# A change to a kernel

A Trainium2 kernel in raw Bass. Each change is traced through the code before it is run; then its result is given, and at the end why.

## The inputs

From the reference program:

~~~python
kernel_name = 'mk_seq_preln_d1_jaxref_r8_d16aee'
_drawn_inputs = setup_inputs
def setup_inputs(seed: int=0):
    np.random.seed(seed)
    _w = jnp.asarray
    def _L0_attn_setup():
        import jax, jax.numpy as jnp
        import numpy as np
        LN_EPS = 1e-05
        def _phi(x):
            return jax.nn.elu(x) + 1.0
        key = jax.random.key(seed)
        ks = jax.random.split(key, 5)
        B, N, D = (4, 1024, 128)
        s = 1.0 / np.sqrt(D)
        return {'H': jax.random.normal(ks[0], (B, N, D), dtype=jnp.float32), 'W_qkv': jax.random.normal(ks[1], (3 * D, D), dtype=jnp.float32) * s, 'b_qkv': jax.random.normal(ks[2], (3 * D,), dtype=jnp.float32) * 0.01, 'W_proj': jax.random.normal(ks[3], (D, D), dtype=jnp.float32) * s, 'b_proj': jax.random.normal(ks[4], (D,), dtype=jnp.float32) * 0.01, 'gamma': jnp.ones((D,), dtype=jnp.float32), 'beta': jnp.zeros((D,), dtype=jnp.float32)}
    _L0_attn_in = _L0_attn_setup()
    def _L0_ffn_setup():
        import jax, jax.numpy as jnp
        import numpy as np
        D_MODEL = 128
        HIDDEN = 512
        N_EXPERTS = 8
        TOP_K = 2
        key = jax.random.key(seed)
        k_x, k_r, k_w1, k_w2 = jax.random.split(key, 4)
        x = jax.random.normal(k_x, (2, 128, D_MODEL), dtype=jnp.float32)
        Wr = jax.random.normal(k_r, (D_MODEL, N_EXPERTS), dtype=jnp.float32) * 0.02
        W1 = jax.random.normal(k_w1, (N_EXPERTS, D_MODEL, HIDDEN), dtype=jnp.float32) * 0.02
        W2 = jax.random.normal(k_w2, (N_EXPERTS, HIDDEN, D_MODEL), dtype=jnp.float32) * 0.02
        return {'x': x, 'Wr': Wr, 'W1': W1, 'W2': W2}
    _L0_ffn_in = _L0_ffn_setup()
    _d = {'L0_attn_H': _L0_attn_in['H'], 'L0_attn_W_qkv': _L0_attn_in['W_qkv'], 'L0_attn_b_qkv': _L0_attn_in['b_qkv'], 'L0_attn_W_proj': _L0_attn_in['W_proj'], 'L0_attn_b_proj': _L0_attn_in['b_proj'], 'L0_attn_gamma': _L0_attn_in['gamma'], 'L0_attn_beta': _L0_attn_in['beta'], 'L0_ffn_Wr': _L0_ffn_in['Wr'], 'L0_ffn_W1': _L0_ffn_in['W1'], 'L0_ffn_W2': _L0_ffn_in['W2']}
    _x0 = _d['L0_attn_H']
    _d['L0_attn_H'] = jax.random.normal(jax.random.fold_in(jax.random.key(seed), 1), (16, 256, 128), dtype=_x0.dtype)
    del _x0
    return _d
def setup_inputs(seed=0):
    import zlib
    import numpy as np
    out = dict(_drawn_inputs(seed))
    spreads = {'L0_attn_gamma': (1.0, 0.2), 'L0_attn_beta': (0.0, 0.1)}
    factors = {'L0_ffn_Wr': 4.756, 'L0_ffn_W1': 4.547, 'L0_ffn_W2': 4.492}
    for name, (base, spread) in spreads.items():
        noise = np.random.default_rng([zlib.crc32(name.encode()), seed]).standard_normal(out[name].shape)
        drawn = base * np.exp(spread * noise) if base else spread * noise
        out[name] = jnp.asarray(drawn.astype(out[name].dtype))
    for name, factor in factors.items():
        out[name] = (out[name] * factor).astype(out[name].dtype)
    return out
~~~

## The kernel

This version passes the check below. Parts that the changes do not touch are left out, as marked.

~~~python
from contextlib import ExitStack
import concourse.bass as bass
from concourse import mybir
ALU = mybir.AluOpType
ACT = mybir.ActivationFunctionType
AX = mybir.AxisListType
F32 = mybir.dt.float32
F16 = mybir.dt.float16
BF16 = mybir.dt.bfloat16
I32 = mybir.dt.int32
P = 128
LN_EPS = 1e-5
DEN_MIN = 1e-6
NEG_HUGE = -3.0e38
# ... lines 15 to 18 left out
        self.least = unroll * (j if isinstance(j, int) else j_min) + c
    def slot(self, k):
        return self.c % k
# ... lines 22 to 25 left out
def build(nc, x, wqkv_t, b_all, wproj_t, gamma, beta, w_router, w1, w2, out):
    D = wproj_t.shape[0]
    TOK = x.shape[0] * x.shape[1] * x.shape[2] // D
    E = w_router.shape[1]
    HID = w1.shape[1] // E
    HEADS = 16
    HD = D // HEADS
    CH = HID // P
    TB = 2
    SEQ = TB * P
    NB = TOK // SEQ
    VW = D + HEADS
    UB = 4
    PT = 2 * TB
    REGION = TOK + P
    ROW = D + 4
# ... lines 42 to 45 left out
    assert D == P and NB % UB == 0 and HID % P == 0
    R = SEQ // HEADS
    assert R == HEADS == 16
    rows_dram = nc.dram_tensor("expert_rows", [E * REGION, ROW], F32, kind="Internal").ap()
    with ExitStack() as ctx:
        def sb(name, shape, dt=F32):
            return ctx.enter_context(nc.sbuf_tensor(name, shape, dt))
# ... lines 53 to 55 left out
            return ctx.enter_context(nc.semaphore(name))
        wqkv = sb("wqkv", [P, 3 * D])
        wproj = sb("wproj", [P, D])
        wproj_mean = sb("wproj_mean", [P, 1])
        wproj2 = sb("wproj2", [P, 2, D])
        wr = sb("wr", [P, E])
        wr_c = sb("wr_c", [P, E])
        w1_sb = sb("w1_sb", [P, E * HID])
# ... lines 64 to 69 stand in the diff
        bias_s = sb("bias_s", [P, 5 * D])
        bias3 = sb("bias3", [P, 5 * D], BF16)
        bias_h = sb("bias_h", [P, 5 * D], BF16)
        bias_m = sb("bias_m", [P, 5 * D], BF16)
        ones_b = sb("ones_b", [P, 4 * P], BF16)
        ones_h = sb("ones_h", [P, P], F16)
        before = sb("before", [P, P], F16)
        ident = sb("ident", [P, P])
# ... lines 78 to 80 left out
        first_key = sb("first_key", [P, PT, E])
# ... lines 82 to 87 left out
        pad_rows = sb("pad_rows", [P, ROW])
        x_sb = sb("x_sb", [P, NB, SEQ])
        stat1 = sb("stat1", [P, 2, TB, 6])
        moments = sb("moments", [P, 2, 3, TB, 2])
        nb1 = sb("nb1", [P, 2, TB])
        rp1 = sb("rp1", [P, 2, TB])
        xn = sb("xn", [P, 2, TB, D])
        xx = sb("xx", [P, 2, TB, D])
# ... lines 96 to 101 stand in the diff
        v_sb = sb("v_sb", [P, 2, TB, VW])
        kv_sb = sb("kv_sb", [P, 2, VW])
        den = sb("den", [P, 2, TB, HEADS])
        rden = sb("rden", [P, 2, TB, HEADS])
        attn = sb("attn", [P, 2, HD, 2 * HEADS])
        regrouped = sb("regrouped", [P, 2, TB, HD, R])
        attnT = sb("attnT", [P, 2, SEQ])
        x1T = sb("x1T", [P, 2, SEQ])
        squares = sb("squares", [P, 2, TB, D], BF16)
        rows = sb("rows", [P, UB, TB, ROW])
        stat3 = sb("stat3", [P, 2, TB, 6])
        logits = sb("logits", [P, PT, E])
        top1 = sb("top1", [P, PT])
        is_top = sb("is_top", [P, PT, E])
        key = sb("key", [P, PT, E])
        top_key = sb("top_key", [P, PT])
        chosen = sb("chosen", [P, PT, E], F16)
        rest = sb("rest", [P, PT, E])
        top2 = sb("top2", [P, PT])
        diff = sb("diff", [P, PT])
        gap = sb("gap", [P, PT])
        exp_gap = sb("exp_gap", [P, PT])
        gate_den = sb("gate_den", [P, PT])
        n_chosen = sb("n_chosen", [P, E])
        seen = sb("seen", [P, E], F16)
        pos_sel = sb("pos_sel", [P, PT, E])
        pos = sb("pos", [P, 2, PT], I32)
# ... lines 129 to 149 left out
        bank = [ps(f"bank{i}", [P, 512]) for i in range(8)]
        xnT_ps = bank[0][:, 0:SEQ]
        attnT_ps = bank[1][:, 0:SEQ]
        x1T_ps = bank[1][:, SEQ:2 * SEQ]
        sum_ps = bank[2][:, 0:VW]
        q_ps = bank[3][:, 0:SEQ]
        kv_ps = bank[4][:, :].rearrange("p (t c) -> p t c", t=TB)
        num_ps = bank[5][:, 0:TB * VW].rearrange("p (t c) -> p t c", t=TB)
        proj_ps = [bank[6 + h][:, :].rearrange("p (t k c) -> p t k c", t=TB, k=2) for h in range(2)]
        logit_ps = bank[2][:, 256:256 + PT * E].rearrange("p (t e) -> p t e", t=PT)
        rank_ps = bank[2][:, 320:320 + PT * E].rearrange("p (t e) -> p t e", t=PT)
        count_ps = bank[2][:, 384:384 + E]
        wr_mean_ps = bank[7][:, 0:E]
        got_ps = [bank[0 + h][:, 0:P] for h in range(2)]
# ... lines 164 to 170 stand in the diff
            "xn_done", "xx_done", "resid_done", "xnT_in_ps", "xnT_done", "q_in_ps", "kv_in_ps",
            "expk_done", "v_done", "expq_done", "phik_done", "phiq_done", "sum_in_ps",
            "kvsum_done", "num_in_ps", "den_done", "rden_done", "attn_done", "regrouped_done",
            "attnT_in_ps", "attnT_done", "proj_in_ps", "moments2_done", "x1_done", "x1T_in_ps",
            "x1T_done", "stats3_done", "row_tail_done",
            "logits_in_ps", "logits_read", "top1_done", "is_top_done", "key_done",
            "top_key_done", "chosen_done", "rest_done", "top2_done", "diff_done", "gap_done",
            "exp_gap_done", "gate_den_done", "n_chosen_done", "ranks_in_ps", "pos_sel_done",
            "seen_done", "pos_done", "counts_in_ps", "table_step", "table_done",
# ... lines 180 to 182 left out
        rows_free = [sem(f"rows_free{h}") for h in range(UB)]
        got_in = [sem(f"got_in{h}") for h in range(UT)]
        out_done = [sem(f"out_done{h}") for h in range(UT)]
        BUSY_AT_START, BUSY_AT_END, BUSY_BETWEEN = 12, 8, 11
        X_CHUNKS = [(0, 1), (1, 2), (2, 4), (4, NB)]
        def pass_1(eng, step):
            def peeled(s):
                def at(lag):
                    return Item(UB, (s - lag) // UB, (s - lag) % UB) if 0 <= s - lag < NB else None
                step(s, at)
            first = 2 * UB
            for s in range(first):
                peeled(s)
            with eng.Fori(first // UB, NB // UB) as j:
                for u in range(UB):
                    step(u, lambda lag: Item(UB, j, u - lag, first // UB))
# ... lines 199 to 224 left out
        def _(sp):
# ... lines 226 to 229 left out
            sp.dma_start(wqkv[:, :], wqkv_t).then_inc(S["weights_in"], 16)
            load_x(1)
            load_x(2)
            sp.dma_start(wproj[:, :], wproj_t).then_inc(S["weights_in"], 16)
            sp.dma_start(wr[:, :], w_router).then_inc(S["weights_in"], 16)
            load_x(3)
            sp.dma_start(w1_sb[:, :], w1).then_inc(S["ffn_in"], 16)
            sp.dma_start(w2_sb[:, :], w2).then_inc(S["ffn_in"], 16)
            sp.wait_ge(S["table_done"], 1)
            for h in range(UB):
                sp.wait_ge(rows_free[h], 16 * (1 + TB * (NB // UB)))
            def step(at):
                t = at(0)
                if t is not None:
                    row = sp.value_load(tile_row[0:1, bass.ds(t.n, 1)], min_val=0, max_val=E * REGION - P)
# ... lines 245 to 252 left out
        def _(pool):
# ... lines 254 to 256 left out
            g.iota(pad_rows[:, TOKEN:TOKEN + 1].bitcast(I32), pattern=[[1, 1]], base=TOK,
                   channel_multiplier=1).then_inc(S["pool_const"], 1)
            g.memset(neg_half[:, :], -0.5)
            g.memset(averaging[:, :], 1.0 / P)
            g.memset(ident[:, :], 0.0).then_inc(S["mask_step"], 1)
            pool.wait_ge(S["mask_step"], 2)
            g.affine_select(out=ident[:, :], in_=ident[:, :], compare_op=ALU.not_equal, fill=1.0,
                            base=0, pattern=[[-1, P]], channel_multiplier=1).then_inc(S["pool_const"], 1)
# ... lines 265 to 271 left out
            for m, pat in parts:
                g.affine_select(out=m, in_=m, compare_op=ALU.is_ge, fill=0.0, base=HD - 1,
                                pattern=[[-a, n] for a, n in pat], channel_multiplier=-1)\
                 .then_inc(S["pool_const"], 1)
            def more_constants():
# ... lines 277 to 295 left out
                g.iota(tile_end[:, :], pattern=[[P, NT]], base=P, channel_multiplier=0,
                       allow_small_or_imprecise_dtypes=True).then_inc(S["pool_const"], 1)
# ... lines 298 to 302 left out
            def scatter(b, last, tile):
                g.indirect_dma_start(
# ... lines 305 to 308 left out
                 .then_inc(rows_free[(b.c - (not last)) % UB], 16)
# ... lines 310 to 319 left out
            def step(u, at):
                b1, b2, b5, b6, b7, b8 = at(1), at(2), at(5), at(6), at(7), at(8)
# ... lines 322 to 324 left out
                if lo < hi:
                    pool.wait_ge(S["eps_added"], u_count(b1, b5, b6))
# ... lines 327 to 332 left out
                if b6 is not None:
                    if b6.least == 0:
                        pool.wait_ge(S["pool_const"], 5)
                    g.tensor_copy(rows[:, b6.slot(UB), :, TOKEN].bitcast(I32),
                                  token_no[:, bass.ds(TB * b6.n, TB)])
                    pool.wait_ge(S["rstd_done"], u_count(b1, b5, b6))
# ... lines 339 to 343 left out
                if b2 is not None:
                    h = b2.slot(2)
                    if b2.least == 0:
                        pool.wait_ge(S["affine_in"], 32)
                    pool.wait_ge(S["xx_done"], b2.n + 1)
# ... lines 349 to 363 left out
        def _(pe):
            t_ = nc.tensor
            def keep_busy(n, out):
                for _ in range(n):
                    t_.matmul(out, ones_b[:, 0:P], ones_b[:, :], start=True, stop=True)
            pe.wait_ge(S["ones_ready"], 1)
            keep_busy(BUSY_AT_START, bank[5][:, :])
            pe.wait_ge(S["pool_const"], 2)
            def step(u, at):
                b1, b2, b3, b4, b5, b6 = at(1), at(2), at(3), at(4), at(5), at(6)
                closes = b6 is not None and b6.c % 2 == 1
                n = pair(b6) if closes else None
                if b3 is not None:
                    h = b3.slot(2)
                    pe.wait_ge(S["phik_done"], b3.n + 1)
                    pe.wait_ge(S["v_done"], b3.n + 1)
                    if closes:
                        pe.wait_ge(S["logits_read"], n + 1)
                    for t in range(TB):
                        mm = t_.matmul(sum_ps, phi_k[:, h, t, :], v_sb[:, h, t, :],
                                       start=t == 0, stop=t == TB - 1)
                    mm.then_inc(S["sum_in_ps"], 1)
                if b2 is not None:
# ... lines 387 to 393 stand in the diff
                        mm = t_.matmul(kv_ps[:, t, :], xnT[:, h, P * t:P * t + P], wqkv[:, D:3 * D],
                                       start=False, stop=True)
                    mm.then_inc(S["kv_in_ps"], 1)
                if b4 is not None:
                    h = b4.slot(2)
                    pe.wait_ge(S["regrouped_done"], b4.n + 1)
                    for t in range(TB):
# ... lines 401 to 434 stand in the diff
                              start=True, stop=False)
                    for t in range(PT - 1):
                        t_.matmul(rank_ps[:, t + 1:PT, :], ones_h[:, :],
                                  chosen[:, t:t + 1, :].to_broadcast([P, PT - 1 - t, E]),
# ... lines 439 to 444 stand in the diff
                    if b4.least == 0:
                        pe.wait_ge(S["proj_const"], 2)
                        pe.wait_ge(S["router_const"], 1)
                    for t in range(TB):
                        t_.matmul(proj_ps[h][:, t, :, :], ones_b[:, 0:P], bias3[:, 3 * D:5 * D],
                                  start=True, stop=False)
                        mm = t_.matmul(proj_ps[h][:, t, :, :], attnT[:, h, P * t:P * t + P], wproj2[:, :, :],
                                       start=False, stop=True)
                    mm.then_inc(S["proj_in_ps"], 1)
                if b5 is not None:
                    h = b5.slot(2)
                    pe.wait_ge(S["x1T_done"], b5.n + 1)
                    if closes:
                        pe.wait_ge(S["pos_sel_done"], n + 1)
                    for t in range(TB):
                        mm = t_.matmul(logit_ps[:, TB * h + t, :], x1T[:, h, P * t:P * t + P], wr_c[:, :],
                                       start=True, stop=True)
                    mm.then_inc(S["logits_in_ps"], 1)
                if b1 is not None:
                    h = b1.slot(2)
                    pe.wait_ge(S["xn_done"], b1.n + 1)
                    for t in range(TB):
                        mm = t_.transpose(xnT_ps[:, P * t:P * t + P], xn[:, h, t, :], ident[:, :])
                    mm.then_inc(S["xnT_in_ps"], 1)
                    if b1.least == 0:
                        pe.wait_ge(S["weights_in"], 48)
                        t_.matmul(wr_mean_ps, averaging[:, :], wr[:, :], start=True, stop=True)\
                          .then_inc(S["router_mean_in_ps"], 1)
            pass_1(pe, step)
            pe.wait_ge(S["seen_done"], NB // 2)
            pe.wait_ge(S["pos_sel_done"], NB // 2)
            t_.matmul(count_ps, ones_h[:, :], seen[:, :], start=True, stop=True).then_inc(S["counts_in_ps"], 1)
            pe.wait_ge(S["ffn_in"], 32)
            pe.wait_ge(S["table_done"], 1)
            keep_busy(BUSY_BETWEEN, bank[7][:, :])
            def step(at):
                t3, t4, t5 = at(3), at(4), at(5)
                if t3 is not None:
                    h = t3.slot(2)
                    pe.wait_ge(S["got_n_done"], t3.n + 1)
                    t_.transpose(got_ps[h], got_n[:, h, :], ident[:, :]).then_inc(S["got_in_ps"], 1)
                if t4 is not None:
# ... lines 487 to 489 left out
                    for c in range(CH):
                        mm = t_.matmul(hid_ps[h][:, c, :], w1_tile[:, h, P * c:P * c + P], got_T[:, h, :],
                                       start=True, stop=True)
                    mm.then_inc(S["hid_in_ps"], 1)
                if t5 is not None:
# ... lines 495 to 497 left out
                    if t5.least >= 2:
                        pe.wait_ge(S["done_ready"], t5.n - 1)
                    for c in range(CH):
                        mm = t_.matmul(y_ps[h], hid[:, h, c, :], w2_sb[:, bass.ds(expert * HID + P * c, P)],
                                       start=c == 0, stop=c == CH - 1)
                    mm.then_inc(S["y_in_ps"], 1)
            pass_2(pe, step)
        @block.scalar
# ... lines 506 to 511 stand in the diff
                b1, b2, b4, b5, b6 = at(1), at(2), at(4), at(5), at(6)
                if b2 is not None:
                    h = b2.slot(2)
                    for t in range(TB):
# ... lines 516 to 533 stand in the diff
                if b1 is not None:
                    h = b1.slot(2)
                    act.wait_ge(S["nb1_done"], b1.n + 1)
                    for t in range(TB):
                        i = a.activation(xn[:, h, t, :], x_tile(b1, t), ACT.Identity,
                                         bias=nb1[:, h, t:t + 1], scale=moments[:, u % 2, 0, t, 1:2])
                    i.then_inc(S["xn_done"], 1)
                if b6 is not None and b6.c % 2 == 1:
                    act.wait_ge(S["gap_done"], pair(b6) + 1)
                    a.activation(exp_gap[:, :], gap[:, :], ACT.Exp).then_inc(S["exp_gap_done"], 1)
                if b4 is not None:
                    h = b4.slot(2)
                    act.wait_ge(S["proj_in_ps"], b4.n + 1)
                    for t in range(TB):
                        i = a.activation(squares[:, h, t, :], proj_ps[h][:, t, 0, :], ACT.Square, scale=D ** -0.5,
                                         accum_out=moments[:, (u + 1) % 2, 1, t, 1:2])
                    i.then_inc(S["moments2_done"], 1)
                if b1 is not None:
                    act.wait_ge(S["xnT_in_ps"], b1.n + 1)
                    a.copy(xnT[:, b1.slot(2), :], xnT_ps).then_inc(S["xnT_done"], 1)
            pass_1(act, step)
            def step(at):
# ... lines 556 to 560 left out
                if t3 is not None:
                    h = t3.slot(2)
                    act.wait_ge(S["got_in_ps"], t3.n + 1)
                    a.copy(got_T[:, h, :], got_ps[h]).then_inc(S["got_T_done"], 1)
            pass_2(act, step)
        @block.vector
        def _(dve):
            v = nc.vector
            v.memset(bias3[:, :], 0.0).then_inc(S["bias_step"], 1)
            v.memset(ones_b[:, :], 1.0).then_inc(S["ones_ready"], 1)
            v.memset(ones_h[:, :], 1.0)
            v.memset(v_sb[:, :, :, D:VW], 1.0)
            ROWS = slice(0, 65)
            def split_high(lo, hi, name, at_step):
                v.tensor_copy(bias_h[ROWS, lo:hi], bias_f[ROWS, lo:hi]).then_inc(S[name], 1)
                dve.wait_ge(S[name], at_step + 1)
                v.tensor_tensor(bias_r[ROWS, lo:hi], bias_f[ROWS, lo:hi], bias_h[ROWS, lo:hi], ALU.subtract)\
                 .then_inc(S[name], 1)
            def split_low(lo, hi, name, at_step, ready, by):
                dve.wait_ge(S[name], at_step + 2)
                v.tensor_copy(bias_m[64:65, lo:hi], bias_r[64:65, lo:hi]).then_inc(S[name], 1)
                v.tensor_copy(bias3[0:1, lo:hi], bias_h[0:1, lo:hi])
                dve.wait_ge(S[name], at_step + 3)
                v.tensor_tensor(bias_s[64:65, lo:hi], bias_r[64:65, lo:hi], bias_m[64:65, lo:hi], ALU.subtract)\
                 .then_inc(S[name], 1)
                v.tensor_copy(bias3[32:33, lo:hi], bias_r[32:33, lo:hi])
                dve.wait_ge(S[name], at_step + 4)
                v.tensor_copy(bias3[64:65, lo:hi], bias_s[64:65, lo:hi]).then_inc(S[ready], by)
# ... lines 589 to 599 stand in the diff
                v.tensor_reduce(wproj_mean[:, :], wproj[:, :], AX.X, ALU.add)
                v.tensor_reduce(bias_mean[ROWS, :], bias_f[ROWS, 3 * D:4 * D], AX.X, ALU.add).then_inc(S["proj_step"], 1)
                dve.wait_ge(S["router_mean_in_ps"], 1)
                v.tensor_tensor(wr_c[:, :], wr[:, :], wr_mean_ps, ALU.subtract).then_inc(S["router_const"], 1)
            def finish_projection():
                dve.wait_ge(S["proj_step"], 1)
                v.tensor_scalar_mul(wproj_mean[:, :], wproj_mean[:, :], 1.0 / D)
                v.tensor_scalar_mul(bias_mean[ROWS, :], bias_mean[ROWS, :], 1.0 / D).then_inc(S["proj_step"], 1)
                dve.wait_ge(S["proj_step"], 2)
                v.scalar_tensor_tensor(bias_f[ROWS, 4 * D:5 * D], bias_f[ROWS, 3 * D:4 * D],
                                       bias_mean[ROWS, 0:1], gamma_b[ROWS, :], ALU.subtract, ALU.mult)
                v.tensor_scalar(bias_f[ROWS, 3 * D:4 * D], bias_f[ROWS, 3 * D:4 * D],
                                bias_mean[ROWS, 0:1], None, ALU.subtract).then_inc(S["proj_step"], 1)
                v.tensor_scalar(wproj2[:, 0, :], wproj[:, :], wproj_mean[:, 0:1], None, ALU.subtract)
                v.scalar_tensor_tensor(wproj2[:, 1, :], wproj[:, :], wproj_mean[:, 0:1], gamma_b[:, :],
                                       ALU.subtract, ALU.mult).then_inc(S["proj_const"], 1)
            def split_projection_bias():
                dve.wait_ge(S["proj_step"], 3)
                split_high(3 * D, 5 * D, "proj_step", 3)
                split_low(3 * D, 5 * D, "proj_step", 3, "proj_const", 1)
            def stats(tag, b, out_stat, src):
                for t in range(TB):
                    i = v.bn_stats(out_stat[:, b.slot(2), t, :], src(t))
                i.then_inc(S[f"stats{tag}_done"], 1)
            def aggregate(tag, b, out_mv, stat):
                dve.wait_ge(S[f"stats{tag}_done"], b.n + 1)
                dve.sem_inc(S["passed_gate"], 1)
                for t in range(TB):
                    i = v.bn_aggr(out_mv(t), stat[:, b.slot(2), t, :])
                i.then_inc(S[f"moments{tag}_done"], 1)
            def per_expert(a):
                return a[:, :].unsqueeze(2).to_broadcast([P, PT, E])
            def coefficients(u, b1, b5, b6):
                h = b1.slot(2)
                dve.wait_ge(S["rstd_done"], u_count(b1, b5, b6))
                v.scalar_tensor_tensor(nb1[:, h, :], moments[:, u % 2, 0, :, 0], -1.0,
                                       moments[:, u % 2, 0, :, 1], ALU.mult, ALU.mult)
                v.tensor_scalar_add(rp1[:, h, :], moments[:, u % 2, 0, :, 1], 1.0).then_inc(S["nb1_done"], 1)
            def step(u, at):
                b0, b1, b2, b3, b4, b5, b6 = at(0), at(1), at(2), at(3), at(4), at(5), at(6)
                closes = b6 is not None and b6.c % 2 == 1
                n = pair(b6) if closes else None
                half = (b6.c // 2) % 2 if closes else None
                if closes:
                    dve.wait_ge(S["logits_in_ps"], b6.n + 1)
                    v.tensor_copy(logits[:, :, :], logit_ps).then_inc(S["logits_read"], 1)
                if closes:
                    dve.wait_ge(S["logits_read"], n + 1)
                    v.tensor_reduce(top1[:, :], logits[:, :, :], AX.X, ALU.max).then_inc(S["top1_done"], 1)
                lo, hi = span(b1, b5, b6)
                if lo < hi:
                    if b1 is not None:
                        dve.wait_ge(S["moments1_done"], b1.n + 1)
                    if b5 is not None:
                        dve.wait_ge(S["moments2_done"], b5.n + 1)
                    if b6 is not None:
                        dve.wait_ge(S["moments3_done"], b6.n + 1)
                    w = moments[:, u % 2, lo:hi, :, 1]
# ... lines 658 to 663 stand in the diff
                    v.tensor_tensor(attn[:, h, :, :].rearrange("p d (t g) -> p t g d", t=TB),
                                    num_ps[:, :, 0:D].rearrange("p t (g d) -> p t g d", g=HEADS),
# ... lines 666 to 685 stand in the diff
                        dve.wait_ge(S["pool_const"], 4)
                    dve.wait_ge(S["sum_in_ps"], b3.n + 1)
                    v.tensor_tensor(kv_sb[:, h, :], sum_ps, head_mask[:, :], ALU.mult)\
                     .then_inc(S["kvsum_done"], 1)
                if closes:
                    dve.wait_ge(S["key_done"], n + 1)
                    v.tensor_reduce(top_key[:, :], key[:, :, :], AX.X, ALU.max).then_inc(S["top_key_done"], 1)
                if b0 is not None:
                    if isinstance(b0.n, int):
                        for c, (first, _) in enumerate(X_CHUNKS):
                            if b0.n == first:
                                dve.wait_ge(x_in[c], 16)
                    stats(1, b0, stat1, lambda t: x_tile(b0, t))
                if b1 is not None and b5 is None:
                    coefficients(u, b1, b5, b6)
                    if b1.least == 0:
                        finish_biases()
                    if b1.least == 1:
                        prepare_projection()
                    if b1.least == 2:
                        split_projection_bias()
                if closes:
# ... lines 708 to 717 stand in the diff
                    dve.wait_ge(rows_free[b5.slot(UB)], 16 * (1 + TB * b5.round()))
                    for t in range(TB):
                        i = v.scalar_tensor_tensor(rows[:, b5.slot(UB), t, 0:D], proj_ps[b5.slot(2)][:, t, 1, :],
# ... lines 721 to 752 stand in the diff
                    v.tensor_tensor(gap[:, :].rearrange("p (b t) -> p b t", b=2),
                                    diff[:, :].rearrange("p (b t) -> p b t", b=2),
                                    rows[:, 2 * half:2 * half + 2, :, RSTD], ALU.mult).then_inc(S["gap_done"], 1)
                if b2 is not None:
                    h = b2.slot(2)
# ... lines 758 to 792 stand in the diff
                count[0] += 1
                ins.then_inc(S["table_step"], 1)
                dve.wait_ge(S["table_step"], count[0])
            v.memset(reached[:, :, 0:1], 1.0)
            dve.wait_ge(S["counts_in_ps"], 1)
            link(v.tensor_tensor(n_tok[:, :], count_ps, region_base[:, :], ALU.subtract))
            link(v.tensor_tensor(over[:, :, :], n_tok[:, :].unsqueeze(2).to_broadcast([P, E, TOK // P]),
                                 step_128[:, :, :], ALU.is_gt))
            link(v.tensor_reduce(n_tiles[:, :], over[:, :, :], AX.X, ALU.add))
            link(v.tensor_tensor(tiles_m[:, :, :], n_tiles[:, :].unsqueeze(1).to_broadcast([P, E, E]),
                                 upto[:, :, :], ALU.mult))
            link(v.tensor_reduce(tiles_upto[:, :], tiles_m[:, :, :], AX.X, ALU.add))
            v.tensor_tensor(reached[:, :, 1:E + 1], tile_no[:, :].unsqueeze(2).to_broadcast([P, NT, E]),
                            tiles_upto[:, :].unsqueeze(1).to_broadcast([P, NT, E]), ALU.is_ge)
            link(v.tensor_tensor(tiles_before[:, :], tiles_upto[:, :], n_tiles[:, :], ALU.subtract))
            v.tensor_tensor(mine[:, :, :], reached[:, :, 0:E], reached[:, :, 1:E + 1], ALU.subtract)
            link(v.scalar_tensor_tensor(row_base[:, :], tiles_before[:, :], float(P), count_ps, ALU.mult, ALU.add))
            link(v.tensor_tensor(row_of[:, :, :], row_base[:, :].unsqueeze(1).to_broadcast([P, NT, E]),
                                 tile_end[:, :].unsqueeze(2).to_broadcast([P, NT, E]), ALU.subtract))
            v.tensor_reduce(passed[:, :], reached[:, :, 1:E + 1], AX.X, ALU.add)
            link(v.tensor_tensor(row_sel[:, :, :], row_of[:, :, :], mine[:, :, :], ALU.mult))
            v.tensor_scalar_min(tile_expert[:, :], passed[:, :], float(E - 1))
            with nc.allow_low_precision("row numbers are whole and below 2^24"):
                v.tensor_reduce(tile_row[:, :], row_sel[:, :, :], AX.X, ALU.add).then_inc(S["table_done"], 1)
            dve.wait_ge(S["table_done"], 1)
            dve.wait_ge(S["ffn_in"], 32)
            def step(at):
# ... lines 820 to 827 left out
                if t2 is not None:
# ... lines 829 to 833 left out
                    v.tensor_scalar(got_n[:, h, :], got[:, s, 0:D], got[:, s, MEAN:MEAN + 1],
                                    got[:, s, RSTD:RSTD + 1], ALU.subtract, ALU.mult).then_inc(S["got_n_done"], 1)
                if t5 is not None:
# ... lines 837 to 842 left out
                    v.scalar_tensor_tensor(done[:, s, :], y_ps[h], got[:, s, GATE:GATE + 1], got[:, s, 0:D],
                                           ALU.mult, ALU.add).then_inc(S["done_ready"], 1)
            pass_2(dve, step)
def kernel(L0_attn_H, L0_attn_W_qkv, L0_attn_b_qkv, L0_attn_W_proj, L0_attn_b_proj, L0_attn_gamma,
# ... lines 847 to 851 left out
    B, N, D = H.shape
    W1, W2 = np.asarray(L0_ffn_W1), np.asarray(L0_ffn_W2)
    E, _, HID = W1.shape
    bias = np.concatenate([np.asarray(L0_attn_b_qkv), np.asarray(L0_attn_b_proj)])
# ... lines 856 to 876 left out
~~~

## The check

Each version is built for the chip and then run in the instruction-level simulator with its race detector on. The run must end, and the outputs must be finite and agree with the reference within bounds. A version can fail by a data race, a semaphore race, a deadlock, NaN or inf, wrong values, a read of memory that it has not written, or a refusal by the build. The simulator fills memory that was never written with NaN and refuses most reads of bytes that still belong to an earlier tile.

## Change 1, to the kernel above

~~~diff
--- before.py
+++ after.py
@@ -64,6 +64,7 @@
         w2_sb = sb("w2_sb", [P, E * HID])
         gamma_b = sb("gamma_b", [P, D])
         beta_b = sb("beta_b", [P, D])
+        bias_q = sb("bias_q", [P, 2])
         bias_f = sb("bias_f", [P, 5 * D])
         bias_mean = sb("bias_mean", [P, 1])
         bias_r = sb("bias_r", [P, 5 * D])
@@ -96,6 +97,7 @@
         resid = sb("resid", [P, UB, TB, D])
         xnT = sb("xnT", [P, 2, SEQ])
         exp_q = sb("exp_q", [P, 2, SEQ])
+        one_q = sb("one_q", [P, 2, SEQ])
         exp_k = sb("exp_k", [P, 2, TB, D])
         phi_q = sb("phi_q", [P, 2, SEQ])
         phi_k = sb("phi_k", [P, 2, TB, D])
@@ -164,7 +166,7 @@
         hid_ps = [bank[2 + h][:, :].rearrange("p (c t) -> p c t", c=CH) for h in range(2)]
         y_ps = [bank[4 + h][:, 0:D] for h in range(2)]
         S = {n: sem(n) for n in (
-            "weights_in", "bias_in", "affine_in", "ffn_in",
+            "weights_in", "bias_in", "bq_in", "bq_ready", "affine_in", "ffn_in",
             "pool_const", "ones_ready", "dve_const", "bias_step", "proj_step", "proj_const", "router_mean_in_ps",
             "router_const", "mask_step",
             "stats1_done", "moments1_done", "moments3_done", "eps_added", "rstd_done", "nb1_done",
@@ -387,7 +389,7 @@
                     h = b2.slot(2)
                     if b2.least == 0:
                         pe.wait_ge(S["weights_in"], 16)
-                        pe.wait_ge(S["dve_const"], 2)
+                        pe.wait_ge(S["dve_const"], 1)
                     pe.wait_ge(S["xnT_done"], b2.n + 1)
                     for t in range(TB):
                         t_.matmul(kv_ps[:, t, :], ones_b[:, 0:P], bias3[:, D:3 * D], start=True, stop=False)
@@ -401,34 +403,18 @@
                         mm = t_.transpose(attnT_ps[:, P * t:P * t + P],
                                           regrouped[:, h, t, :, :].rearrange("p d r -> p (d r)"), ident[:, :])
                     mm.then_inc(S["attnT_in_ps"], 1)
-                if b3 is not None:
-                    h = b3.slot(2)
-                    pe.wait_ge(S["kvsum_done"], b3.n + 1)
-                    pe.wait_ge(S["phiq_done"], b3.n + 1)
-                    for t in range(TB):
-                        mm = t_.matmul(num_ps[:, t, :], phi_q[:, h, P * t:P * t + P], kv_sb[:, h, :],
-                                       start=True, stop=True)
-                    mm.then_inc(S["num_in_ps"], 1)
                 if b2 is not None:
                     h = b2.slot(2)
                     if b2.least >= 1:
-                        pe.wait_ge(S["phiq_done"], b2.n)
-                    t_.matmul(q_ps, bias3[:, 0:D], ones_b[:, 0:SEQ], start=True, stop=False)
-                    t_.matmul(q_ps, wqkv[:, 0:D], xnT[:, h, :], start=False, stop=True)\
+                        pe.wait_ge(S["expq_done"], b2.n)
+                    t_.matmul(q_ps, wqkv[:, 0:D], xnT[:, h, :], start=True, stop=True)\
                       .then_inc(S["q_in_ps"], 1)
-                if b4 is None and b5 is not None:
-                    keep_busy(BUSY_AT_END, bank[5][:, :])
-                if b5 is not None:
-                    pe.wait_ge(S["x1_done"], b5.n + 1)
-                    if b4 is not None:
-                        pe.wait_ge(S["attnT_done"], b4.n + 1)
-                    for t in range(TB):
-                        mm = t_.transpose(x1T_ps[:, P * t:P * t + P], rows[:, b5.slot(UB), t, 0:D], ident[:, :])
-                    mm.then_inc(S["x1T_in_ps"], 1)
                 if closes:
                     if b6.least == 1:
                         pe.wait_ge(S["pool_const"], 5)
                     pe.wait_ge(S["chosen_done"], n + 1)
+                    if b3 is not None:
+                        pe.wait_ge(S["kvsum_done"], b3.n + 1)
                     if b6.least >= 2:
                         pe.wait_ge(S["seen_done"], n)
                     t_.matmul(rank_ps, ones_h[:, :], seen[:, :].unsqueeze(1).to_broadcast([P, PT, E]),
@@ -439,6 +425,23 @@
                                   start=False, stop=False)
                     t_.matmul(rank_ps, before[:, :], chosen[:, :, :], start=False, stop=True)\
                       .then_inc(S["ranks_in_ps"], 1)
+                if b3 is not None:
+                    h = b3.slot(2)
+                    pe.wait_ge(S["kvsum_done"], b3.n + 1)
+                    pe.wait_ge(S["phiq_done"], b3.n + 1)
+                    for t in range(TB):
+                        mm = t_.matmul(num_ps[:, t, :], phi_q[:, h, P * t:P * t + P], kv_sb[:, h, :],
+                                       start=True, stop=True)
+                    mm.then_inc(S["num_in_ps"], 1)
+                if b4 is None and b5 is not None:
+                    keep_busy(BUSY_AT_END, bank[5][:, :])
+                if b5 is not None:
+                    pe.wait_ge(S["x1_done"], b5.n + 1)
+                    if b4 is not None:
+                        pe.wait_ge(S["attnT_done"], b4.n + 1)
+                    for t in range(TB):
+                        mm = t_.transpose(x1T_ps[:, P * t:P * t + P], rows[:, b5.slot(UB), t, 0:D], ident[:, :])
+                    mm.then_inc(S["x1T_in_ps"], 1)
                 if b4 is not None:
                     h = b4.slot(2)
                     pe.wait_ge(S["attnT_done"], b4.n + 1)
@@ -506,6 +509,7 @@
         def _(act):
             a = nc.scalar
             act.dma_start(bias_f[0:65, 0:4 * D], b_all.partition_broadcast(65)).then_inc(S["bias_in"], 16)
+            act.dma_start(bias_q[:, 0:1], b_all[0:D].rearrange("(c a) -> c a", a=1)).then_inc(S["bq_in"], 16)
             act.dma_start(gamma_b[:, :], gamma.partition_broadcast(P)).then_inc(S["affine_in"], 16)
             act.dma_start(beta_b[:, :], beta.partition_broadcast(P)).then_inc(S["affine_in"], 16)
             def step(u, at):
@@ -516,18 +520,21 @@
                         i = a.activation(xx[:, h, t, :], x_tile(b2, t), ACT.Identity,
                                          bias=nb1[:, h, t:t + 1], scale=rp1[:, h, t:t + 1])
                     i.then_inc(S["xx_done"], 1)
+                if b4 is not None:
+                    act.wait_ge(S["attnT_in_ps"], b4.n + 1)
+                    a.copy(attnT[:, b4.slot(2), :], attnT_ps).then_inc(S["attnT_done"], 1)
                 if b2 is not None:
                     h = b2.slot(2)
                     act.wait_ge(S["kv_in_ps"], b2.n + 1)
                     a.copy(v_sb[:, h, :, 0:D], kv_ps[:, :, D:2 * D]).then_inc(S["v_done"], 1)
                     a.activation(exp_k[:, h, :, :], kv_ps[:, :, 0:D], ACT.Exp, bias=-1.0).then_inc(S["expk_done"], 1)
-                if b4 is not None:
-                    act.wait_ge(S["attnT_in_ps"], b4.n + 1)
-                    a.copy(attnT[:, b4.slot(2), :], attnT_ps).then_inc(S["attnT_done"], 1)
                 if b2 is not None:
                     h = b2.slot(2)
                     act.wait_ge(S["q_in_ps"], b2.n + 1)
-                    a.activation(exp_q[:, h, :], q_ps, ACT.Exp, bias=-1.0).then_inc(S["expq_done"], 1)
+                    if b2.least == 0:
+                        act.wait_ge(S["bq_ready"], 1)
+                    a.activation(one_q[:, h, :], q_ps, ACT.Identity, bias=bias_q[:, 1:2])
+                    a.activation(exp_q[:, h, :], q_ps, ACT.Exp, bias=bias_q[:, 0:1]).then_inc(S["expq_done"], 1)
                 if b5 is not None:
                     act.wait_ge(S["x1T_in_ps"], b5.n + 1)
                     a.copy(x1T[:, b5.slot(2), :], x1T_ps).then_inc(S["x1T_done"], 1)
@@ -589,11 +596,13 @@
             def prepare_biases():
                 dve.wait_ge(S["bias_in"], 16)
                 dve.wait_ge(S["bias_step"], 1)
-                v.tensor_scalar_add(bias_f[ROWS, 0:2 * D], bias_f[ROWS, 0:2 * D], 1.0).then_inc(S["bias_step"], 1)
+                v.tensor_scalar_add(bias_f[ROWS, D:2 * D], bias_f[ROWS, D:2 * D], 1.0).then_inc(S["bias_step"], 1)
                 dve.wait_ge(S["bias_step"], 2)
-                split_high(0, 3 * D, "bias_step", 2)
+                split_high(D, 3 * D, "bias_step", 2)
             def finish_biases():
-                split_low(0, 3 * D, "bias_step", 2, "dve_const", 2)
+                split_low(D, 3 * D, "bias_step", 2, "dve_const", 1)
+                dve.wait_ge(S["bq_in"], 16)
+                v.tensor_scalar_add(bias_q[:, 1:2], bias_q[:, 0:1], 1.0).then_inc(S["bq_ready"], 1)
             def prepare_projection():
                 dve.wait_ge(S["affine_in"], 32)
                 dve.wait_ge(S["weights_in"], 48)
@@ -658,6 +667,10 @@
                     v.tensor_scalar_add(w, w, LN_EPS).then_inc(S["eps_added"], 1)
                 if b1 is not None and b1.least == 0:
                     prepare_biases()
+                if closes:
+                    dve.wait_ge(S["top1_done"], n + 1)
+                    v.tensor_tensor(is_top[:, :, :], logits[:, :, :], per_expert(top1), ALU.is_equal)\
+                     .then_inc(S["is_top_done"], 1)
                 if b4 is not None:
                     h = b4.slot(2)
                     dve.wait_ge(S["rden_done"], b4.n + 1)
@@ -666,20 +679,16 @@
                                     rden[:, h, :, :].unsqueeze(3).to_broadcast([P, TB, HEADS, HD]),
                                     ALU.mult).then_inc(S["attn_done"], 1)
                 if closes:
-                    dve.wait_ge(S["top1_done"], n + 1)
-                    v.tensor_tensor(is_top[:, :, :], logits[:, :, :], per_expert(top1), ALU.is_equal)\
-                     .then_inc(S["is_top_done"], 1)
+                    if b6.least == 1:
+                        dve.wait_ge(S["pool_const"], 5)
+                    dve.wait_ge(S["is_top_done"], n + 1)
+                    v.tensor_tensor(key[:, :, :], is_top[:, :, :], first_key[:, :, :], ALU.mult)\
+                     .then_inc(S["key_done"], 1)
                 if b4 is not None:
                     h = b4.slot(2)
                     dve.wait_ge(S["attn_done"], b4.n + 1)
                     v.transpose(regrouped[:, h, :, :, :].rearrange("p a d r -> p d a r"),
                                 attn[:, h, :, :]).then_inc(S["regrouped_done"], 1)
-                if closes:
-                    if b6.least == 1:
-                        dve.wait_ge(S["pool_const"], 5)
-                    dve.wait_ge(S["is_top_done"], n + 1)
-                    v.tensor_tensor(key[:, :, :], is_top[:, :, :], first_key[:, :, :], ALU.mult)\
-                     .then_inc(S["key_done"], 1)
                 if b3 is not None:
                     h = b3.slot(2)
                     if b3.least == 0:
@@ -708,10 +717,6 @@
                     dve.wait_ge(S["top_key_done"], n + 1)
                     v.tensor_tensor(chosen[:, :, :], key[:, :, :], per_expert(top_key), ALU.is_equal)\
                      .then_inc(S["chosen_done"], 1)
-                if closes:
-                    dve.wait_ge(S["chosen_done"], n + 1)
-                    v.scalar_tensor_tensor(rest[:, :, :], chosen[:, :, :], NEG_HUGE, logits[:, :, :],
-                                           ALU.mult, ALU.add).then_inc(S["rest_done"], 1)
                 if b5 is not None:
                     dve.wait_ge(S["rstd_done"], u_count(b1, b5, b6))
                     dve.wait_ge(S["resid_done"], b5.n + 1)
@@ -721,32 +726,38 @@
                                                    moments[:, u % 2, 1, t, 1:2], resid[:, b5.slot(UB), t, :],
                                                    ALU.mult, ALU.add)
                     i.then_inc(S["x1_done"], 1)
+                if closes:
+                    dve.wait_ge(S["chosen_done"], n + 1)
+                    v.scalar_tensor_tensor(rest[:, :, :], chosen[:, :, :], NEG_HUGE, logits[:, :, :],
+                                           ALU.mult, ALU.add).then_inc(S["rest_done"], 1)
+                if closes:
+                    v.tensor_reduce(n_chosen[:, :], chosen[:, :, :].rearrange("p t e -> p e t"), AX.X, ALU.add)\
+                     .then_inc(S["n_chosen_done"], 1)
+                if closes:
+                    dve.wait_ge(S["ranks_in_ps"], n + 1)
+                    v.tensor_tensor(pos_sel[:, :, :], rank_ps, chosen[:, :, :], ALU.mult)\
+                     .then_inc(S["pos_sel_done"], 1)
+                if b1 is not None and b5 is not None:
+                    coefficients(u, b1, b5, b6)
+                if closes:
+                    dve.wait_ge(S["rest_done"], n + 1)
+                    v.tensor_reduce(top2[:, :], rest[:, :, :], AX.X, ALU.max).then_inc(S["top2_done"], 1)
+                if b5 is not None:
+                    dve.wait_ge(S["x1_done"], b5.n + 1)
+                    stats(3, b5, stat3, lambda t: rows[:, b5.slot(UB), t, 0:D])
+                if closes:
+                    dve.wait_ge(S["top2_done"], n + 1)
+                    v.tensor_tensor(diff[:, :], top2[:, :], top1[:, :], ALU.subtract).then_inc(S["diff_done"], 1)
                 if b3 is not None:
                     h = b3.slot(2)
                     dve.wait_ge(S["num_in_ps"], b3.n + 1)
                     v.tensor_scalar_max(den[:, h, :, :], num_ps[:, :, D:VW], DEN_MIN).then_inc(S["den_done"], 1)
                 if closes:
-                    dve.wait_ge(S["rest_done"], n + 1)
-                    v.tensor_reduce(top2[:, :], rest[:, :, :], AX.X, ALU.max).then_inc(S["top2_done"], 1)
-                if closes:
-                    v.tensor_reduce(n_chosen[:, :], chosen[:, :, :].rearrange("p t e -> p e t"), AX.X, ALU.add)\
-                     .then_inc(S["n_chosen_done"], 1)
-                if closes:
-                    dve.wait_ge(S["top2_done"], n + 1)
-                    v.tensor_tensor(diff[:, :], top2[:, :], top1[:, :], ALU.subtract).then_inc(S["diff_done"], 1)
-                if b0 is not None:
-                    if b0.least >= 2:
-                        dve.wait_ge(S["xn_done"], b0.n - 1)
-                    aggregate(1, b0, lambda t: moments[:, (u + 1) % 2, 0, t, :], stat1)
-                if b1 is not None and b5 is not None:
-                    coefficients(u, b1, b5, b6)
+                    dve.wait_ge(S["pos_sel_done"], n + 1)
+                    with nc.allow_low_precision("row numbers are whole and below 2^24"):
+                        v.tensor_reduce(pos[:, half, :], pos_sel[:, :, :], AX.X, ALU.add)
                 if b5 is not None:
-                    dve.wait_ge(S["x1_done"], b5.n + 1)
-                    stats(3, b5, stat3, lambda t: rows[:, b5.slot(UB), t, 0:D])
-                if closes:
-                    dve.wait_ge(S["ranks_in_ps"], n + 1)
-                    v.tensor_tensor(pos_sel[:, :, :], rank_ps, chosen[:, :, :], ALU.mult)\
-                     .then_inc(S["pos_sel_done"], 1)
+                    aggregate(3, b5, lambda t: moments[:, (u + 1) % 2, 2, t, :], stat3)
                 if closes:
                     dve.wait_ge(S["row_tail_done"], b6.n + 1)
                     dve.wait_ge(S["diff_done"], n + 1)
@@ -758,35 +769,33 @@
                     dve.wait_ge(S["expk_done"], b2.n + 1)
                     v.scalar_tensor_tensor(phi_k[:, h, :, :], exp_k[:, h, :, :], 1.0, kv_ps[:, :, 0:D],
                                            ALU.min, ALU.max).then_inc(S["phik_done"], 1)
-                if b3 is not None:
-                    h = b3.slot(2)
-                    dve.wait_ge(S["den_done"], b3.n + 1)
-                    v.reciprocal(rden[:, h, :, :], den[:, h, :, :]).then_inc(S["rden_done"], 1)
-                if closes:
-                    dve.wait_ge(S["n_chosen_done"], n + 1)
-                    v.tensor_tensor(seen[:, :], seen[:, :], n_chosen[:, :], ALU.add).then_inc(S["seen_done"], 1)
-                if closes:
-                    dve.wait_ge(S["pos_sel_done"], n + 1)
-                    with nc.allow_low_precision("row numbers are whole and below 2^24"):
-                        v.tensor_reduce(pos[:, half, :], pos_sel[:, :, :], AX.X, ALU.add)
-                if closes:
-                    dve.wait_ge(S["exp_gap_done"], n + 1)
-                    v.tensor_scalar_add(gate_den[:, :], exp_gap[:, :], 1.0).then_inc(S["gate_den_done"], 1)
                 if b2 is not None:
                     h = b2.slot(2)
                     dve.wait_ge(S["expq_done"], b2.n + 1)
                     v.scalar_tensor_tensor(phi_q[:, h, :].rearrange("p (c r) -> p r c", r=R),
                                            exp_q[:, h, :].rearrange("p (r c) -> p r c", r=R), 1.0,
-                                           q_ps.rearrange("p (r c) -> p r c", r=R), ALU.min, ALU.max)\
+                                           one_q[:, h, :].rearrange("p (r c) -> p r c", r=R), ALU.min, ALU.max)\
                      .then_inc(S["phiq_done"], 1)
                 if b2 is not None and b2.least == 0:
                     finish_projection()
+                if b3 is not None:
+                    h = b3.slot(2)
+                    dve.wait_ge(S["den_done"], b3.n + 1)
+                    v.reciprocal(rden[:, h, :, :], den[:, h, :, :]).then_inc(S["rden_done"], 1)
+                if closes:
+                    dve.wait_ge(S["exp_gap_done"], n + 1)
+                    v.tensor_scalar_add(gate_den[:, :], exp_gap[:, :], 1.0).then_inc(S["gate_den_done"], 1)
+                if b0 is not None:
+                    if b0.least >= 2:
+                        dve.wait_ge(S["xn_done"], b0.n - 1)
+                    aggregate(1, b0, lambda t: moments[:, (u + 1) % 2, 0, t, :], stat1)
                 if closes:
                     dve.wait_ge(S["gate_den_done"], n + 1)
                     v.reciprocal(rows[:, 2 * half:2 * half + 2, :, GATE],
                                  gate_den[:, :].rearrange("p (b t) -> p b t", b=2)).then_inc(S["pos_done"], 1)
-                if b5 is not None:
-                    aggregate(3, b5, lambda t: moments[:, (u + 1) % 2, 2, t, :], stat3)
+                if closes:
+                    dve.wait_ge(S["n_chosen_done"], n + 1)
+                    v.tensor_tensor(seen[:, :], seen[:, :], n_chosen[:, :], ALU.add).then_inc(S["seen_done"], 1)
             pass_1(dve, step)
             count = [0]
             def link(ins):
~~~

### Trace

**Step 1. The diff in order.**
- New `bias_q` [P,2] F32, 8 B per partition.
- New `one_q` [P,2,SEQ], 2 KiB per partition.
- New semaphores `bq_in` and `bq_ready`.
- PE `kv_ps` matmul: `dve_const` threshold goes from 2 to 1.
- PE: num (bank 5) and x1T (bank 1) move below the ranks (bank 2). q (bank 3) loses its bias matmul and waits on `expq_done`, not `phiq_done`. Ranks gain a `kvsum_done` wait.
- ACT queue: DMA into `bias_q[:, 0:1]`.
- ACT: the attnT copy precedes v/exp_k; `one_q` is added; the exp bias becomes an operand.
- DVE biases: the q columns leave the split, and `bias_q[:, 1:2]` is formed.
- DVE: is_top, key, rest, n_chosen, pos_sel, den, pos, both aggregates, rden and seen are reordered. phi_q reads `one_q`.

**Step 2. Is the arithmetic of q unchanged?** Formerly `q_ps` held q+b+1 and exp used bias -1. Now `q_ps` holds Wx, `exp_q = exp(Wx+b)` and `one_q = Wx+(b+1)`. `ALU.min, ALU.max` gives max(min(exp,1), one_q), the same elu+1. The old bias used `bias3[:, 0:D]` as stationary operand, so column c went to partition c. The new DMA puts `b_all[c]` on partition c. The channel order agrees.

**Step 3. Is `bias_q` written before it is read?** Column 0 comes from the DMA, counting `bq_in` to 16. DVE in `finish_biases` (step 1, `b1.least == 0`) waits 16, writes column 1 and increments `bq_ready`. ACT waits `bq_ready` at `b2.least == 0`, step 2, before both activations. Column 0 is covered through DVE's wait. The DMA is issued before ACT's loop, so DVE cannot block it. [P,1] pointer operands are legal for an ACTIVATE, whose inputs may lie in PSUM.

**Step 4. Bias semaphores by hand.** `bias_step`: memset 1, add 2, `split_high` 3 and 4, `split_low` waits 4, then 5, then 6, and the last copy adds 1 to `dve_const`. PE waits 1. Only D:3D of `bias3` is used by kv, and that range is still split on rows 0:65. `bias3[:, 0:D]` has no printed reader left.

**Step 5. With `phiq_done` gone from q, can ACT overwrite `exp_q` or `one_q` while DVE reads them?** At step s, item s-2 takes slot s%2, last read by phi_q of item s-4. PE at step s-1 ran num for item s-4, after waiting `phiq_done >= s-3`. The q matmul of step s follows on PE, then `q_in_ps`, then ACT. At s=10: num(6) at step 9 waited 7, so phi_q(6) ended before q(8). Closed by num's wait one step earlier.

**Step 6. Bank 3 itself.** DVE no longer reads it. Both readers are ACT, and `expq_done` is on the second; ScalarE is strict FIFO, so the increment follows `one_q` too, as `xn_done` follows both its tiles. q(8) waits `expq_done >= 8`, items 0 to 7. The matmul is a complete `start=True, stop=True` group.

**Step 7. phi_q's slot.** phi_q(s-2) overwrites the data num(s-4) read. DVE's den at step s-1 waited `num_in_ps` for s-4. Ordered.

**Step 8. Bank 2 under the moved ranks.** The Trainium skill's PSUM page says different engines on one bank and quadrant collide even at disjoint columns. The kv-sum read on DVE must be over before the rank write; num's `kvsum_done` wait is now later, but PE's `chosen_done` wait before the ranks is met by a DVE instruction issued after kvsum in the same step. The added `pe.wait_ge(S["kvsum_done"], b3.n + 1)` stands before ranks. With b3 None (s >= NB+3) no sum is pending. Logits follow num, hence kvsum; in a closing step they also wait `pos_sel_done`. The next sum comes after that; in the last closing step b5 is None but only count follows, with its own wait. Logits read against sum is held by `logits_read`.

**Step 9. Banks 1 and 5.** x1T waits `attnT_done` before writing bank 1, and logits wait `x1T_done` before the next attnT. num(b3) follows attnT(b4), which waits `regrouped_done`, so attn has finished reading bank 5; den(b4) ran earlier still. Tail `keep_busy` at step NB+4 follows the last regroup wait of NB+3.

**Step 10. Is there a cycle in a closing step?** PE: sum, kv, attnT, q, ranks, num, x1T, proj, logits, xnT. DVE: is_top, attn, key, regroup, kvsum, chosen, x1, rest, n_chosen, pos_sel, coefficients, top2, stats3, diff, den, pos, aggregate 3, gap, phi_k, phi_q, rden, gate_den, aggregate 1, gate, seen. pos_sel needs ranks, which need regroup, kvsum and chosen, all earlier on DVE, plus `expq_done` and seen from earlier steps. ACT's x1T copy needs x1 and attnT; xn needs coefficients, after pos_sel. den needs num, whose phi_q is from step s-1. gate_den needs exp_gap, after xn and gap, both reachable. phi_k needs A's exp_k, which now follows attnT's copy, and regroup comes earlier. No cycle appears; on PE, DVE and ACT non-closing steps only drop waits. At step 1 `finish_biases` needs only DMA and DVE work.

**Step 11. Does aggregate 3 overwrite moments that Pool still reads?** It now runs before `row_tail_done` is waited for in a closing step. It writes `moments[(u+1)%2, 2]`, the half that Pool's row tail used one step before, when the step did not close. x1 in the same DVE step waits `rstd_done` for this step, and Pool issues that operation after the previous row tail. Each Q7 core takes its share in order, and completion needs all eight cores, so the earlier reads are over. Both x1 and aggregate 3 require b5. That suspicion closes on x1's `rstd_done` wait. Aggregate 1 still waits `xn_done >= b0.n - 1`.

**Step 12. Is `pos[:, half, :]` written too early?** Its last readers are the scatters of pair n-2, items 2n-4 and 2n-3. Their increments feed `rows_free`, waited for by x1 of items up to 2n+1, at steps before pair n closes. The earlier reduce stays safe. `pos_done` remains on the later gate reciprocal.

**Step 13. Router chain.** n_chosen reads chosen after rest's wait on `chosen_done`. pos waits `pos_sel_done`; seen waits `n_chosen_done`, and stands after pos_sel, so ranks of n have read the old seen. Ranks n+1 wait `seen_done`. rden waits `den_done`; attn next step waits `rden_done`.

**Step 14. What stays hidden.** `aggregate` increments `passed_gate`, and the two calls have swapped order; no printed line waits on it. Other uses in left-out lines cannot be judged. Growth of 2 KiB is small.

**Step 15. Weighing.** No printed access loses its order. The riskiest new access is `one_q` against phi_q two items back, closed by num's `phiq_done` wait in the previous step; next is aggregate 3, closed by `rstd_done`. The residual risk is an unseen wait on `passed_gate` or a builder rule on the 4-byte-row DMA. The forecast is a pass.

Verdict before the run: it passes the check (chance of passing: 85 in 100).

### Result

The version passed the check.

## Why change 1 passed

A near version failed with a data race:

~~~text
RaceCondition: Single-core race (core 0)
READ(chosen) without proper synchronization with prior op WRITE(chosen) which is DVE instruction #127, but this READ is only synchronized with DVE instructions through #124.
Prior Instruction I-3101 : DVE TensorTensor wait:S[top_key_done]>=1 out=[dt.float16@chosen_set:[[32, 128], [1, 32]]] in=[dt.float32@key_set:[[32, 128], [1, 32]], dt.float32@top_key_set:[[4, 128], [1, 4], [0, 8]]] op=AluOpType.is_equal  update:S[chosen_done]++1
Current Instruction I-3107 : DVE TensorReduce out=[dt.float32@n_chosen_set:[[8, 128], [1, 8]]] in=[dt.float16@chosen_set:[[32, 128], [1, 8], [8, 4]]] op=AluOpType.add axis=AxisListType.X  update:S[n_chosen_done]++1
~~~

From that version to this one:

~~~diff
--- before.py
+++ after.py
@@ -728,10 +728,10 @@
                     i.then_inc(S["x1_done"], 1)
                 if closes:
-                    v.tensor_reduce(n_chosen[:, :], chosen[:, :, :].rearrange("p t e -> p e t"), AX.X, ALU.add)\
-                     .then_inc(S["n_chosen_done"], 1)
-                if closes:
                     dve.wait_ge(S["chosen_done"], n + 1)
                     v.scalar_tensor_tensor(rest[:, :, :], chosen[:, :, :], NEG_HUGE, logits[:, :, :],
                                            ALU.mult, ALU.add).then_inc(S["rest_done"], 1)
+                if closes:
+                    v.tensor_reduce(n_chosen[:, :], chosen[:, :, :].rearrange("p t e -> p e t"), AX.X, ALU.add)\
+                     .then_inc(S["n_chosen_done"], 1)
                 if closes:
                     dve.wait_ge(S["ranks_in_ps"], n + 1)
~~~

The place that could most easily break is two of the DVE readers of `chosen`, `rest` and `n_chosen`. The change moves `rest` below x1 and puts the `n_chosen` reduction directly after it. `n_chosen` has no wait of its own; it is covered only because `dve.wait_ge(S["chosen_done"], n + 1)` stands before `rest`, earlier on the same queue.

The near version differs only in that order: it issues the reduction before that wait. Its message names the pair, the write of `chosen` by I-3101 (DVE instruction #127, `S[chosen_done]++1`) and the read by I-3107, synchronized only through #124. The x1 instructions in between wait on other semaphores and do not cover #127.

The deciding rule is in the message and agrees with the Trainium skill's Vector engine page: queue order on the engine does not make a same-engine read-after-write safe; a wait on the writer's semaphore does. In the earlier passing kernel the same reduction also followed the wait before `rest`.

Three other accesses that the change adds or reorders hold by printed lines. `bias_q` is covered by `bq_in` and `bq_ready`. Reuse of `one_q` is covered by num's `phiq_done` wait one step earlier. The kv-sum read of bank 2 is kept from the rank write by PE's `chosen_done` wait and by the added `kvsum_done` wait.

On a chip. No chip run of this version is shown, and a pass in the simulator leaves that open.

The trace in hindsight. The forecast was right. Step 13 decided it: "n_chosen reads chosen after rest's wait on `chosen_done`" is the order the near version lacks. The recounted numbers hold: `bias_step` waits of 4, 5 and 6; num(6) waiting for 7 at step 9; `expq_done >= 8` for q(8); items 2n-4 and 2n-3 in step 12; 2 KiB for `one_q`. Steps 11 and 12 rested partly on left-out Pool lines for the rstd operation, the row tail and the scatters. The pass settles, for the build and simulator only, the doubts of steps 14 and 15 about `passed_gate` and the 4-byte-row DMA.

To carry over. When DVE blocks are reordered, check each reader that carries no wait of its own for an earlier wait, on the same queue, that covers the write it reads; Vector queue order alone does not make that read safe.
